# A change to a kernel

A Trainium2 kernel in raw Bass. Each change is traced through the code before it is run; then its result is given, and at the end why.

## The inputs

From the reference program:

~~~python
kernel_name = 'mk_adj_ffn_d4_adj_r2_3319c2'
~~~

The reference program's inputs, by name, type and shape:

~~~text
x: float32 [1354, 128]
adj: float32 [1354, 1354]
L0_gnn_W: float32 [128, 128]
L0_ffn_ln_w: float32 [128]
L0_ffn_ln_b: float32 [128]
L0_ffn_W: float32 [128, 128]
L0_ffn_b: float32 [128]
L1_gnn_W: float32 [128, 128]
L1_gnn_b: float32 [128]
L1_ffn_ln1_w: float32 [128]
L1_ffn_ln2_w: float32 [128]
L1_ffn_wq: float32 [128, 128]
L1_ffn_wk: float32 [64, 128]
L1_ffn_wv: float32 [64, 128]
L1_ffn_wo: float32 [128, 128]
L1_ffn_router_w: float32 [8, 128]
L1_ffn_w1: float32 [8, 341, 128]
L1_ffn_w2: float32 [8, 128, 341]
L1_ffn_w3: float32 [8, 341, 128]
L2_gnn_W: float32 [128]
L2_ffn_router_w1: float32 [128, 64]
L2_ffn_router_b1: float32 [64]
L2_ffn_router_w2: float32 [64, 6]
L2_ffn_router_b2: float32 [6]
L2_ffn_expert_w1: float32 [6, 128, 128]
L2_ffn_expert_b1: float32 [6, 128]
L2_ffn_expert_w2: float32 [6, 128, 128]
L2_ffn_expert_b2: float32 [6, 128]
L2_ffn_expert_w3: float32 [6, 128, 128]
L2_ffn_expert_b3: float32 [6, 128]
L3_gnn_W: float32 [128, 128]
L3_ffn_Wr: float32 [128, 8]
L3_ffn_br: float32 [8]
L3_ffn_W1: float32 [8, 128, 128]
L3_ffn_b1: float32 [8, 128]
L3_ffn_g1: float32 [8, 128]
L3_ffn_be1: float32 [8, 128]
L3_ffn_m1: float32 [8, 128]
L3_ffn_v1: float32 [8, 128]
L3_ffn_W2: float32 [8, 128, 128]
L3_ffn_b2: float32 [8, 128]
L3_ffn_g2: float32 [8, 128]
L3_ffn_be2: float32 [8, 128]
L3_ffn_m2: float32 [8, 128]
L3_ffn_v2: float32 [8, 128]
L3_ffn_Wo: float32 [8, 128, 128]
L3_ffn_bo: float32 [8, 128]
~~~

## The kernel

This version passes the check below. Parts that the changes do not touch are left out, as marked.

~~~python
from contextlib import ExitStack
import numpy as np
import concourse.bass as bass
from concourse import mybir
F32 = mybir.dt.float32
F32R = mybir.dt.float32r
ALU = mybir.AluOpType
ACT = mybir.ActivationFunctionType
AX = mybir.AxisListType
P = 128
T = 1354
NT = -(-T // P)
TP = NT * P
GROUPS = [range(4 * g, min(4 * g + 4, NT)) for g in range(-(-NT // 4))]
NG = len(GROUPS)
WIDTH = [P * len(g) for g in GROUPS]
COLS = [slice(512 * g, 512 * g + WIDTH[g]) for g in range(NG)]
FG = [range(3 * g, min(3 * g + 3, NT)) for g in range(-(-NT // 3))]
NF = len(FG)
FCOLS = [slice(P * g[0], P * (g[-1] + 1)) for g in FG]
EPS_LN = 1e-5
ITERS = 30
HID = 3 * P
EPS_RMS = 1e-6
EPS_BN = 1e-3
E1, E2, E3 = 8, 6, 8
MASKED = -1e30
GAIN = 100.0
HEADS, KV_HEADS, HD = 4, 2, 32
def tile(buf, t):
    return buf[:, t * P:(t + 1) * P]
def recurrent_slots(eng, slot):
    end = ITERS * NF
    def fixed(n):
        slot(lambda c: (n + c) % NF, lambda c: n + c + 1, lambda c: 0 <= n + c < end)
    for n in range(-NF, 0):
        fixed(n)
    with eng.Fori(0, ITERS - 1) as i:
        for k in range(NF):
            slot(lambda c: (k + c) % NF, lambda c: i * NF + (k + c + 1), lambda c: True)
    for n in range(end - NF, end):
        fixed(n)
class Unit:
    def __init__(self, n, at, expert, pair):
        self.n = n
        self.group = at % NG
        self.slot = at // NG % 2
        self.parity = at % 2
        self.expert = expert
        self.pair = pair
def expert_slots(eng, experts, lag, work):
    two = 2 * NG
    total = NG * experts
    def fixed(n):
        work(lambda c: Unit(n + c, n + c, (n + c) // NG, (n + c) // two) if 0 <= n + c < total else None)
    for n in range(two):
        fixed(n)
    with eng.Fori(0, experts // 2 - 2) as i:
        for k in range(two):
            work(lambda c: Unit(i * two + (two + k + c), k + c, i * 2 + (2 + (k + c) // NG), i + (1 + (k + c) // two)))
    for n in range(total - two, total + lag):
        fixed(n)
def wait_count(eng, semaphore, count):
    if not isinstance(count, int) or count > 0:
        eng.wait_ge(semaphore, count)
def build(nc, d, out, adj_lo_dram):
    ctx = ExitStack()
    with ctx:
        def sb(name, shape, dt=F32):
            return ctx.enter_context(nc.sbuf_tensor(name, shape, dt))
        def sem(name):
            return ctx.enter_context(nc.semaphore(name))
# ... lines 73 to 78 left out
        R = [sb(f"work{i}", [P, TP]) for i in range(5)]
        ident = sb("ident", [P, P])
# ... lines 81 to 108 left out
        lg = sb("lg", [P, NT, 8])
        probs = sb("probs", [P, NT, 8])
        first = sb("first", [P, NT, 8])
        second = sb("second", [P, NT, 8])
        score = sb("score", [P, NT, 8])
        wgt = sb("wgt", [P, NT, 8])
        descend = sb("descend", [P, 8])
        rt = sb("rt", [P, 6, NT])
        w_raw = R[0][:, 0:2 * HID]
        w_hi = [sb(f"w_hi{i}", [P, 2 * HID], F32R) for i in range(2)]
        w_lo = [sb(f"w_lo{i}", [P, 2 * HID], F32R) for i in range(2)]
        w2_both = sb("w2_both", [P, 2 * HID])
        w2 = [w2_both[:, HID * i:HID * (i + 1)] for i in range(2)]
        k_scratch = w2_both[0:64, :]
        wcol = [sb(f"wcol{i}", [P, NT]) for i in range(2)]
        pcol = [sb(f"pcol{i}", [P, 4]) for i in range(2)]
        par2 = sb("par2", [P, 4, 8])
        par3 = sb("par3", [P, 4, 8])
# ... lines 127 to 132 left out
        r2_b2 = sb("r2_b2", [P, 8])
# ... lines 134 to 136 left out
        r3_b = sb("r3_b", [P, 8])
        b3 = sb("b3", [8, 2, P])
# ... lines 139 to 151 left out
        PS = [ctx.enter_context(nc.psum_tensor(f"bank{b}", [P, 512], F32)) for b in range(8)]
# ... lines 153 to 180 left out
        s_xup = sem("x_updated")
# ... lines 182 to 220 left out
        s_e = sem("exp_ready")
        s_pv = sem("pv_done")
        s_y = sem("head_output_ready")
        s_yl = sem("head_sums_copied")
        s_wo = sem("attention_projected")
        s_x2 = sem("attention_residual")
        s_lgp = sem("router_product")
        s_lg = sem("logits_shifted")
        s_ex = sem("router_exp")
        s_wgt = sem("expert_weights_ready")
        s_hid = sem("router_hidden_product")
        s_hidc = sem("router_hidden_ready")
        s_m2 = sem("top2_difference")
        s_e2 = sem("top2_exp")
# ... lines 235 to 246 left out
        s_wtc = sem("weights_transposed_copied")
# ... lines 248 to 250 left out
        s_exp = [{k: sem(f"l{n}_{k}") for k in ("even_loaded", "odd_loaded", "w1_hi", "w1_lo", "product1", "hidden1", "product2", "hidden2",
                                                "product3", "column", "accumulated")} for n in (2, 3)]
# ... lines 253 to 257 left out
        QS = [adj_lo[:, h, :] for h in range(HEADS)]
        KS = [adj_lo[:, HEADS + v, :] for v in range(KV_HEADS)]
        QH, QL, KHL = (adj_lo[:, HEADS + KV_HEADS + n, :] for n in range(3))
        VA = R[0][:].rearrange("p (t v c) -> p t v c", v=KV_HEADS, c=2 * HD)
        PT = [R[1][:, 0:512], R[1][:, 512:1024], R[2][:, 0:512]]
        RL = R[2][:, 512:1024]
        YT = R[3]
        MT = R[4][:, 0:512].rearrange("p (t h c) -> p t h c", h=HEADS, c=HD)
        HB = [[R[1 + j][:, 512 * b:512 * b + 512] for j in range(3)] for b in range(2)]
        SB = [R[4][:, 512 * b:512 * b + 512] for b in range(2)]
# ... lines 268 to 270 left out
        def max_pieces(g, h):
            for t in GROUPS[g]:
                for c in range(g + 1):
                    yield t, 512 * c, (512 if c < g else (t - 4 * g + 1) * P), c
        def key_steps(g):
            for kt in range(GROUPS[g][-1] + 1):
                yield kt, max(0, kt - 4 * g) * P
        def keys_before(g, h):
            return sum(HEADS * len(list(key_steps(b))) for b in range(g)) + h * len(list(key_steps(g)))
# ... lines 280 to 322 left out
            def moe_up(e):
                sp.dma_start(w_raw.rearrange("p (a n) -> p a n", a=1), d["moe_w13"][:, bass.ds(e, 1), :]).then_inc(s_raw, 16)
            def moe_down(e, s):
                sp.dma_start(w2[s].rearrange("p (a n) -> p a n", a=1), d["moe_w2"][:, bass.ds(e, 1), :]).then_inc(s_w2[s], 16)
# ... lines 327 to 345 left out
                def load(e, s):
                    sp.dma_start(w2[s].rearrange("p (a n) -> p a n", a=1), d[src][:, bass.ds(e, 1), :]).then_inc(loaded[s], 16)
# ... lines 348 to 358 left out
        def _(pe):
# ... lines 360 to 375 left out
            def aggregate(q, self_loop):
                for g in range(NG):
                    pe.wait_ge(s_hi, NG * aggregate.calls + g + 1)
                    pe.wait_ge(s_lo, NG * aggregate.calls + g + 1)
                    if g < NG - 1:
                        for k in GROUPS[g]:
                            for c in range(NG):
                                tile_product(k, c, k == 0, False)
                            if self_loop:
                                self_product(k)
                for c in range(NG):
                    for k in GROUPS[-1]:
                        last = tile_product(k, c, False, k == NT - 1 and not (self_loop and c == NG - 1))
                    if self_loop and c == NG - 1:
                        for k in GROUPS[-1]:
                            last = self_product(k, stop=k == NT - 1)
                    last.then_inc(s_agg, 1)
                aggregate.calls += 1
            aggregate.calls = 0
            def tile_product(k, c, first, end):
                dst = PS[c][:, 0:WIDTH[c]]
                mm(dst, tile(split_hi, k), adj_hi[:, k, COLS[c]], start=first, stop=False)
                mm(dst, tile(split_hi, k), adj_lo[:, k, COLS[c]], start=False, stop=False)
                return mm(dst, tile(split_lo, k), adj_hi[:, k, COLS[c]], start=False, stop=end)
            def self_product(k, stop=False):
                dst = tile(PS[k // 4], k % 4)
                mm(dst, tile(split_hi, k), ident_r[:], start=False, stop=False)
                return mm(dst, tile(split_lo, k), ident_r[:], start=False, stop=stop)
            def mix(q, w):
                for g in range(NG):
                    pe.wait_ge(s_aggt, NG * q + g + 1)
                    for t in GROUPS[g]:
                        dst = tile(PS[3 + g], t % 4)
                        if w is None:
                            last = nc.tensor.transpose(dst, tile(R[1], t), ident[:])
                        else:
                            last = mm(dst, tile(R[1], t), gnn_w[:, w, :], start=True, stop=True)
                    last.then_inc(s_mix, 1)
# ... lines 414 to 433 left out
            def transpose_operand(n):
                for g in range(NG):
                    pe.wait_ge(s_tin, NG * n + g + 1)
                    for t in GROUPS[g]:
                        last = nc.tensor.transpose(tile(PS[g], t % 4), tile(R[0], t), ident[:])
                    last.then_inc(s_tt, 1)
            def three(dst, a_hi, a_lo, b_hi, b_lo, start=True, stop=True):
                mm(dst, a_hi, b_hi, start=start, stop=False)
                mm(dst, a_hi, b_lo, start=False, stop=False)
                return mm(dst, a_lo, b_hi, start=False, stop=stop)
# ... lines 444 to 465 left out
            def values(n, g, h, step, first_key, last_key):
                kt, o = step
                pe.wait_ge(s_e, n + 1)
                mm(PS[5 + (g * HEADS + h) % 2][0:2 * HD, o:WIDTH[g]], VA[:, kt, h // 2, :], PT[n % 3][:, 0:WIDTH[g] - o],
                   start=first_key, stop=last_key).then_inc(s_pv, 1)
# ... lines 471 to 543 left out
            expert_slots(pe, E1, 1, moe)
            pe.wait_ge(s_reload, 16 * (E1 - 1))
            pe.wait_ge(s_ma, NG * E1)
            aggregate(2, False)
            mix(2, None)
            def bias_term(n, experts):
                pe.wait_ge(s_wgt, n + 1)
                for g in range(NG):
                    for t in GROUPS[g]:
                        last = mm(PS[g][0:experts, (t % 4) * P:(t % 4 + 1) * P], wgt[:, t, 0:experts], ident[:], start=True, stop=True)
                    last.then_inc(s_wt, 1)
                for g in range(NG):
                    pe.wait_ge(s_wtc, NG * n + g + 1)
                    for t in GROUPS[g]:
                        last = mm(tile(PS[3 + g], t % 4), R[3][0:experts, t * P:(t + 1) * P], b3[0:experts, n, :], start=True, stop=True)
                    last.then_inc(s_b3, 1)
            def expert_layer(n, experts):
                sems = s_exp[n]
                def work(unit):
                    one, two, three_ = unit(0), unit(-1), unit(-2)
                    if one:
                        if one.group == 0:
                            pe.wait_ge(sems["w1_lo"], one.expert + 1)
                        three(PS[one.parity][:, 0:WIDTH[one.group]], w_hi[one.slot][:, 0:P], w_lo[one.slot][:, 0:P],
                              split_hi[:, COLS[one.group]], split_lo[:, COLS[one.group]]).then_inc(sems["product1"], 1)
                    if two:
                        pe.wait_ge(sems["hidden1"], two.n + 1)
                        mm(PS[2 + two.parity][:, 0:WIDTH[two.group]], w2[two.slot][:, P:2 * P], HB[two.parity][0][:, 0:WIDTH[two.group]],
                           start=True, stop=True).then_inc(sems["product2"], 1)
                    if three_:
                        pe.wait_ge(sems["hidden2"], three_.n + 1)
                        wait_count(pe, sems["accumulated"], three_.n - 1)
                        for t in GROUPS[three_.group]:
                            last = mm(tile(PS[4 + three_.parity], t % 4), tile(HB[three_.parity][1], t % 4), w2[three_.slot][:, 2 * P:3 * P],
                                      start=True, stop=True)
                        last.then_inc(sems["product3"], 1)
                expert_slots(pe, experts, 2, work)
            transpose_operand(2)
            pe.wait_ge(s_tlo, 3 * NG)
            pe.wait_ge(s_xup, 1)
            pe.wait_ge(s_wlo, 3)
            for g in range(NG):
                three(PS[3 + g][:, 0:WIDTH[g]], r2_hi[:], r2_lo[:], split_hi[:, COLS[g]], split_lo[:, COLS[g]]).then_inc(s_hid, 1)
            for t in range(NT):
                if t % 4 == 0:
                    pe.wait_ge(s_hidc, t // 4 + 1)
                last = mm(PS[6][:, t * 8:t * 8 + E2], R[1][0:64, t * P:(t + 1) * P], r2_w2[0:64, 0:E2], start=True, stop=True)
            last.then_inc(s_lgp, 1)
            bias_term(0, E2)
            pe.wait_ge(s_xup, 2)
            expert_layer(0, E2)
            pe.wait_ge(s_exp[0]["accumulated"], NG * E2)
            aggregate(3, False)
            mix(3, 2)
            transpose_operand(3)
            pe.wait_ge(s_tlo, 4 * NG)
            for t in range(NT):
                last = three(PS[6][:, t * 8:t * 8 + 8], tile(split_hi, t), tile(split_lo, t), r3_hi[:], r3_lo[:])
            last.then_inc(s_lgp, 1)
            bias_term(1, E3)
            pe.wait_ge(s_xup, 4)
            expert_layer(1, E3)
        @block.scalar
        def _(act):
            order = [0]
            def link(ins):
                order[0] += 1
                ins.then_inc(s_act, 1)
                act.wait_ge(s_act, order[0])
            for k in range(NT):
                act.wait_ge(s_adj[k % 4], 16 * (k // 4 + 1))
                nc.scalar.activation(adj_hi[:, k, :], R[k % 4][:], ACT.Copy).then_inc(s_adj_hi, 1)
            act.wait_ge(s_deg_row, 1)
            for g in range(NG):
                ins = nc.scalar.activation(R[4][0:1, COLS[g]], PS[g][0:1, 0:WIDTH[g]], ACT.Copy)
            ins.then_inc(s_deg_sb, 1)
            def hi_part(n):
                for g in range(NG):
                    act.wait_ge(s_feat, NG * n + g + 1)
                    nc.scalar.activation(split_hi[:, COLS[g]], R[0][:, COLS[g]], ACT.Copy).then_inc(s_hi, 1)
            def copy_aggregate(q):
                for g in range(NG):
                    act.wait_ge(s_agg, NG * q + g + 1)
                    if q == 2:
                        ins = nc.scalar.activation(R[1][:, COLS[g]], PS[g][:, 0:WIDTH[g]], ACT.Identity, scale=l2_scale[:, 0:1])
                    else:
                        ins = nc.scalar.activation(R[1][:, COLS[g]], PS[g][:, 0:WIDTH[g]], ACT.Copy)
                    ins.then_inc(s_aggt, 1)
# ... lines 632 to 658 left out
            def squares(n):
                for g in range(NG):
                    if n == 0:
                        act.wait_ge(s_xn, g + 1)
                    else:
                        act.wait_ge(s_x2, g + 1)
                    for t in GROUPS[g]:
                        ins = nc.scalar.activation(tile(R[1], t), tile(xn, t), ACT.Square, accum_out=ssq[:, t:t + 1])
                    ins.then_inc(s_sq3, 1)
            def operand_hi(n):
                for g in range(NG):
                    act.wait_ge(s_tt, NG * n + g + 1)
                    nc.scalar.activation(split_hi[:, COLS[g]], PS[g][:, 0:WIDTH[g]], ACT.Copy).then_inc(s_thi, 1)
# ... lines 672 to 689 left out
            def copy_head(g, h):
                act.wait_ge(s_pv, keys_before(g, h) + len(list(key_steps(g))))
                if h == 0 and g > 0:
                    act.wait_ge(s_y, g)
                bank = PS[5 + (g * HEADS + h) % 2]
                nc.scalar.activation(YT[HD * h:HD * (h + 1), COLS[g]], bank[0:HD, 0:WIDTH[g]], ACT.Copy)
                nc.scalar.activation(RL[HD * h:HD * (h + 1), 0:WIDTH[g]], bank[HD:2 * HD, 0:WIDTH[g]], ACT.Copy).then_inc(s_yl, 1)
# ... lines 697 to 719 left out
            operand_hi(1)
            def router_exp(n):
                act.wait_ge(s_lg, n + 1)
                nc.scalar.activation(probs[:], lg[:], ACT.Exp).then_inc(s_ex, 1)
            router_exp(0)
            nc.scalar.preload_act_table(ACT.Silu)
            def split_moe(s, count):
                act.wait_ge(s_raw, count)
                nc.scalar.activation(w_hi[s][:], w_raw, ACT.Copy, scale=a_ln2[:, 0:1]).then_inc(s_mhi, 1)
            def moe(unit):
                up = unit(0)
                if not up:
                    return
                w = WIDTH[up.group]
                for j in range(3):
                    b = (up.parity + j) % 2
                    act.wait_ge(s_mp, up.n * 3 + (j + 1))
                    nc.scalar.activation(SB[b][:, 0:w], PS[b][:, 0:w], ACT.Silu).then_inc(s_ms, 1)
                if up.group == 1 and unit(NG):
                    split_moe(1 - up.slot, up.expert * 16 + 32)
            split_moe(0, 16)
            expert_slots(act, E1, 0, moe)
            hi_part(2)
            copy_aggregate(2)
            def expert_layer(n, experts):
                sems = s_exp[n]
                def hidden(layer, u):
                    act.wait_ge(sems[f"product{layer}"], u.n + 1)
                    w = WIDTH[u.group]
                    nc.scalar.activation(HB[u.parity][layer - 1][:, 0:w], PS[2 * (layer - 1) + u.parity][:, 0:w], ACT.Relu,
                                         scale=pcol[u.slot][:, 2 * layer - 2:2 * layer - 1],
                                         bias=pcol[u.slot][:, 2 * layer - 1:2 * layer]).then_inc(sems[f"hidden{layer}"], 1)
                def work(unit):
                    one, two, ahead = unit(0), unit(-1), unit(NG)
                    if one:
                        hidden(1, one)
                    if two:
                        hidden(2, two)
                    if one and one.group == 1 and ahead:
                        split_expert(n, ahead.slot, ahead.pair * 16 + 16)
                split_expert(n, 0, 16)
                expert_slots(act, experts, 1, work)
            def split_expert(n, s, count):
                sems = s_exp[n]
                act.wait_ge(sems["odd_loaded" if s else "even_loaded"], count)
                nc.scalar.activation(w_hi[s][:, 0:P], w2[s][:, 0:P], ACT.Copy).then_inc(sems["w1_hi"], 1)
            def transposed_weights(n, experts):
                for g in range(NG):
                    act.wait_ge(s_wt, NG * n + g + 1)
                    nc.scalar.activation(R[3][0:experts, COLS[g]], PS[g][0:experts, 0:WIDTH[g]], ACT.Copy).then_inc(s_wtc, 1)
            operand_hi(2)
            for g in range(NG):
                act.wait_ge(s_hid, g + 1)
                nc.scalar.activation(R[1][:, COLS[g]], PS[3 + g][:, 0:WIDTH[g]], ACT.Relu, bias=r2_b1[:, 0:1]).then_inc(s_hidc, 1)
            router_exp(1)
            act.wait_ge(s_m2, 1)
            nc.scalar.activation(rt[:, 5, :], rt[:, 4, :], ACT.Exp).then_inc(s_e2, 1)
            transposed_weights(0, E2)
            expert_layer(0, E2)
            hi_part(3)
            copy_aggregate(3)
            operand_hi(3)
            router_exp(2)
            transposed_weights(1, E3)
            expert_layer(1, E3)
        @block.gpsimd
        def _(pool):
            order = [0]
            def link(ins):
                order[0] += 1
                ins.then_inc(s_pool, 1)
                pool.wait_ge(s_pool, order[0])
# ... lines 792 to 822 left out
            def slot(place, count, valid):
                if valid(1):
                    g = place(1)
                    c = slice(FG[g][0], FG[g][-1] + 1)
                    pool.wait_ge(s_hv, count(1))
                    nc.gpsimd.tensor_tensor(rs[:, c], mv[:, c, 1], eps_h[:, c], ALU.add).then_inc(s_ve, 1)
                    pool.wait_ge(s_ve, count(1))
                    nc.gpsimd.tensor_tensor(rss[:, c], rs[:, c], power[:, c], ALU.pow).then_inc(s_hr, 1)
                if valid(4):
                    c = FCOLS[place(4)]
                    pool.wait_ge(s_t, count(4))
                    nc.gpsimd.tensor_tensor(R[0][:, c], R[0][:, c], R[1][:, c], ALU.add).then_inc(s_h1, 1)
            recurrent_slots(pool, slot)
            rstd(2)
            def rms(n):
                for g in range(NG):
                    c = slice(GROUPS[g][0], GROUPS[g][-1] + 1)
                    pool.wait_ge(s_sq3, NG * n + g + 1)
                    link(nc.gpsimd.tensor_scalar(ssq[:, c], ssq[:, c], 1 / P, EPS_RMS, ALU.mult, ALU.add))
                    nc.gpsimd.tensor_tensor(rnorm[:, c], ssq[:, c], power[:, c], ALU.pow).then_inc(s_rms, 1)
# ... lines 843 to 854 left out
        def _(dve):
            order = [0]
            def link(ins):
                order[0] += 1
                ins.then_inc(s_dve, 1)
                dve.wait_ge(s_dve, order[0])
            def adj_tile(k):
                dve.wait_ge(s_adj_hi, k + 1)
                nc.vector.tensor_tensor(adj_lo[:, k, :], R[k % 4][:], adj_hi[:, k, :].bitcast(F32), ALU.subtract).then_inc(s_adj_lo, 1)
            def norm_stats(src):
                for g in range(NG):
                    for t in GROUPS[g]:
                        ins = nc.vector.bn_stats(stats[:, t, :], tile(src, t))
                    link(ins)
                    for t in GROUPS[g]:
                        ins = nc.vector.bn_aggr(mv[:, t, :], stats[:, t, :])
                    ins.then_inc(s_var, 1)
            def normalise(dst, n, ready, groups=GROUPS):
                for group in groups:
                    dve.wait_ge(s_rstd, NG * n + group[-1] // 4 + 1)
                    for t in group:
                        ins = nc.vector.tensor_scalar(tile(dst, t), tile(x, t), mv[:, t, 0:1], rss[:, t:t + 1], ALU.subtract, ALU.mult)
                    ins.then_inc(ready, 1)
            def lo_part(n):
                for g in range(NG):
                    dve.wait_ge(s_hi, NG * n + g + 1)
                    nc.vector.tensor_tensor(split_lo[:, COLS[g]], R[0][:, COLS[g]], split_hi[:, COLS[g]].bitcast(F32), ALU.subtract).then_inc(s_lo, 1)
            def operand_lo(n):
                for g in range(NG):
                    dve.wait_ge(s_thi, NG * n + g + 1)
                    nc.vector.tensor_tensor(split_lo[:, COLS[g]], PS[g][:, 0:WIDTH[g]], split_hi[:, COLS[g]].bitcast(F32), ALU.subtract).then_inc(s_tlo, 1)
            def times_rms(n):
                for g in range(NG):
                    dve.wait_ge(s_rms, NG * n + g + 1)
                    for t in GROUPS[g]:
                        ins = nc.vector.tensor_scalar(tile(R[0], t), tile(xn, t), rnorm[:, t:t + 1], None, ALU.mult)
                    ins.then_inc(s_tin, 1)
            def over(small, experts):
                return small.unsqueeze(2).to_broadcast([P, NT, experts])
            def softmax(n, experts, bias):
                dve.wait_ge(s_lgp, n + 1)
                src = PS[6][:, 0:NT * 8].rearrange("p (t e) -> p t e", e=8)[:, :, 0:experts]
                l, p = lg[:, :, 0:experts], probs[:, :, 0:experts]
                if bias is None:
                    link(nc.vector.tensor_copy(l, src))
                else:
                    link(nc.vector.tensor_tensor(l, src, bias[:, 0:experts].unsqueeze(1).to_broadcast([P, NT, experts]), ALU.add))
                link(nc.vector.tensor_reduce(rt[:, 0, :], l, AX.X, ALU.max))
                nc.vector.tensor_tensor(l, l, over(rt[:, 0, :], experts), ALU.subtract).then_inc(s_lg, 1)
                dve.wait_ge(s_ex, n + 1)
                link(nc.vector.tensor_reduce(rt[:, 0, :], p, AX.X, ALU.add))
                link(nc.vector.reciprocal(rt[:, 1, :], rt[:, 0, :]))
                link(nc.vector.tensor_tensor(p, p, over(rt[:, 1, :], experts), ALU.mult))
            def best(onehot, src, experts, value):
                sc = score[:, :, 0:experts]
                link(nc.vector.tensor_reduce(rt[:, value, :], src, AX.X, ALU.max))
                link(nc.vector.tensor_tensor(sc, src, over(rt[:, value, :], experts), ALU.is_equal))
                link(nc.vector.tensor_tensor(sc, sc, descend[:, 0:experts].unsqueeze(1).to_broadcast([P, NT, experts]), ALU.mult))
                link(nc.vector.tensor_reduce(rt[:, 0, :], sc, AX.X, ALU.max))
                link(nc.vector.tensor_tensor(onehot, sc, over(rt[:, 0, :], experts), ALU.is_equal))
            def top2(experts):
                f, s2, l, p = (b[:, :, 0:experts] for b in (first, second, lg, probs))
                best(f, p, experts, 2)
                link(nc.vector.scalar_tensor_tensor(l, f, -2.0, p, ALU.mult, ALU.add))
                best(s2, l, experts, 3)
            def accumulate(dst_bank, s, g):
                for t in GROUPS[g]:
                    ins = nc.vector.scalar_tensor_tensor(tile(x, t), tile(dst_bank, t % 4), wcol[s][:, t:t + 1], tile(x, t), ALU.mult, ALU.add)
                return ins
            def later_layers():
# ... lines 925 to 960 left out
                def divide(g):
                    dve.wait_ge(s_yl, HEADS * (g + 1))
                    link(nc.vector.reciprocal(RL[:, 0:WIDTH[g]], RL[:, 0:WIDTH[g]]))
                    nc.vector.tensor_tensor(YT[:, COLS[g]], YT[:, COLS[g]], RL[:, 0:WIDTH[g]], ALU.mult).then_inc(s_y, 1)
                for kind, g, h, item in schedule:
# ... lines 966 to 970 left out
                    elif kind == "rows":
# ... lines 972 to 980 left out
                        nc.vector.scalar_tensor_tensor(MT[:, 0:nt, :, 1], m_neg[:, 0:n].rearrange("p (t h) -> p t h", h=HEADS), -1.0, hi3,
                                                       ALU.mult, ALU.subtract).then_inc(s_m, 1)
                    elif kind == "key":
                        continue
# ... lines 985 to 990 left out
                for g in range(NG):
                    dve.wait_ge(s_wo, g + 1)
                    nc.vector.tensor_tensor(xn[:, COLS[g]], xn[:, COLS[g]], PS[g][:, 0:WIDTH[g]], ALU.add).then_inc(s_x2, 1)
                dve.wait_ge(s_x2, NG)
                link(nc.vector.tensor_tensor(x[:], x[:], xn[:], ALU.add))
                times_rms(1)
                operand_lo(1)
                softmax(0, E1, None)
                top2(E1)
                link(nc.vector.tensor_tensor(rt[:, 4, :], rt[:, 2, :], rt[:, 3, :], ALU.add))
                link(nc.vector.tensor_scalar(rt[:, 4, :], rt[:, 4, :], 1e-9, None, ALU.add))
                link(nc.vector.reciprocal(rt[:, 5, :], rt[:, 4, :]))
                link(nc.vector.tensor_tensor(wgt[:], first[:], over(rt[:, 2, :], E1), ALU.mult))
                link(nc.vector.tensor_tensor(second[:], second[:], over(rt[:, 3, :], E1), ALU.mult))
                link(nc.vector.tensor_tensor(wgt[:], wgt[:], second[:], ALU.add))
                link(nc.vector.tensor_tensor(wgt[:], wgt[:], over(rt[:, 5, :], E1), ALU.mult))
                def split_moe(s, count):
                    dve.wait_ge(s_mhi, count)
                    nc.vector.scalar_tensor_tensor(w_lo[s][:], w_raw, a_ln2[:, 0:1], w_hi[s][:].bitcast(F32), ALU.mult, ALU.subtract).then_inc(s_mlo, 1)
                def moe(unit):
                    up, down, ahead = unit(0), unit(-1), unit(NG)
                    if up:
# ... lines 1013 to 1020 left out
                    if down:
                        wait_count(dve, s_ma, down.n - 2)
                        if down.group == 0:
                            nc.vector.tensor_copy(wcol[down.slot][:].unsqueeze(2), wgt[:, :, bass.ds(down.expert, 1)]).then_inc(s_wcol, 1)
                            dve.wait_ge(s_wcol, down.expert + 1)
                        dve.wait_ge(s_my, down.n + 1)
                        accumulate(PS[4 + down.parity], down.slot, down.group).then_inc(s_ma, 1)
                split_moe(0, 1)
                expert_slots(dve, E1, 1, moe)
                dve.wait_ge(s_ma, NG * E1)
                norm_stats(x)
                normalise(R[0], 4, s_feat)
                lo_part(2)
                for g in range(NG):
                    dve.wait_ge(s_mix, 2 * NG + g + 1)
                    ins = nc.vector.tensor_tensor(x[:, COLS[g]], x[:, COLS[g]], PS[3 + g][:, 0:WIDTH[g]], ALU.add)
                ins.then_inc(s_xup, 1)
                dve.wait_ge(s_xup, 1)
                def add_bias_term(n):
                    for g in range(NG):
                        dve.wait_ge(s_b3, NG * n + g + 1)
                        ins = nc.vector.tensor_tensor(x[:, COLS[g]], x[:, COLS[g]], PS[3 + g][:, 0:WIDTH[g]], ALU.add)
                    return ins
                def expert_layer(n, experts, par):
                    sems = s_exp[n]
                    def split_expert(e, s):
                        nc.vector.tensor_copy(pcol[s][:].unsqueeze(2), par[:, :, bass.ds(e, 1)])
                        dve.wait_ge(sems["w1_hi"], e + 1)
                        nc.vector.tensor_tensor(w_lo[s][:, 0:P], w2[s][:, 0:P], w_hi[s][:, 0:P].bitcast(F32), ALU.subtract).then_inc(sems["w1_lo"], 1)
                    def work(unit):
                        one, three_, ahead = unit(0), unit(-2), unit(NG)
                        if one and one.group == 1 and ahead:
                            wait_count(dve, sems["hidden2"], one.n - 1)
                            split_expert(ahead.expert, ahead.slot)
                        if three_:
                            wait_count(dve, sems["accumulated"], three_.n - 2)
                            if three_.group == 0:
                                nc.vector.tensor_copy(wcol[three_.slot][:].unsqueeze(2), wgt[:, :, bass.ds(three_.expert, 1)]).then_inc(sems["column"], 1)
                                dve.wait_ge(sems["column"], three_.expert + 1)
                            dve.wait_ge(sems["product3"], three_.n + 1)
                            accumulate(PS[4 + three_.parity], three_.slot, three_.group).then_inc(sems["accumulated"], 1)
                    split_expert(0, 0)
                    expert_slots(dve, experts, 2, work)
                    dve.wait_ge(sems["accumulated"], NG * experts)
                norm_stats(x)
                normalise(R[0], 5, s_tin)
                operand_lo(2)
                softmax(1, E2, r2_b2)
                top2(E2)
                nc.vector.tensor_tensor(rt[:, 4, :], rt[:, 3, :], rt[:, 2, :], ALU.subtract).then_inc(s_m2, 1)
                dve.wait_ge(s_e2, 1)
                link(nc.vector.tensor_scalar(rt[:, 0, :], rt[:, 5, :], 1.0, None, ALU.add))
                link(nc.vector.reciprocal(rt[:, 1, :], rt[:, 0, :]))
                link(nc.vector.tensor_tensor(rt[:, 5, :], rt[:, 5, :], rt[:, 1, :], ALU.mult))
                w = wgt[:, :, 0:E2]
                link(nc.vector.tensor_tensor(w, first[:, :, 0:E2], over(rt[:, 1, :], E2), ALU.mult))
                link(nc.vector.tensor_tensor(second[:, :, 0:E2], second[:, :, 0:E2], over(rt[:, 5, :], E2), ALU.mult))
                nc.vector.tensor_tensor(w, w, second[:, :, 0:E2], ALU.add).then_inc(s_wgt, 1)
                dve.wait_ge(s_wgt, 1)
                add_bias_term(0).then_inc(s_xup, 1)
                dve.wait_ge(s_xup, 2)
                expert_layer(0, E2, par2)
                norm_stats(x)
                normalise(R[0], 6, s_feat)
                lo_part(3)
                for g in range(NG):
                    dve.wait_ge(s_mix, 3 * NG + g + 1)
                    for t in GROUPS[g]:
                        ins = nc.vector.scalar_tensor_tensor(tile(x, t), tile(PS[3 + g], t % 4), sinv[:, t:t + 1], tile(x, t), ALU.mult, ALU.add)
                ins.then_inc(s_xup, 1)
                dve.wait_ge(s_xup, 3)
                dve.wait_ge(s_bnr, 2)
                for k in range(2):
                    link(nc.vector.tensor_tensor(par3[:, 2 * k, :], bn[:, 5 * k, :], bn[:, 5 * k + 3, :], ALU.mult))
# ... lines 1095 to 1097 left out
                norm_stats(x)
                normalise(R[0], 7, s_tin)
                operand_lo(3)
                softmax(2, E3, r3_b)
                nc.vector.tensor_copy(wgt[:], probs[:]).then_inc(s_wgt, 1)
                dve.wait_ge(s_wgt, 2)
                add_bias_term(1).then_inc(s_xup, 1)
                dve.wait_ge(s_xup, 4)
                expert_layer(1, E3, par3)
            dve.wait_ge(s_consts, 1)
            nc.vector.tensor_copy(ones_r[:], ones[:]).then_inc(s_consts, 1)
            dve.wait_ge(s_small, 5 * 16)
# ... lines 1110 to 1182 left out
        def _(sp):
            sp.wait_ge(s_final, 1)
            full = NT - 1
            sp.dma_start(out[0:full * P, :].rearrange("(t p) c -> p t c", p=P),
                         x[:, 0:full * P].rearrange("p (t c) -> p t c", c=P)).then_inc(s_out, 16)
            sp.dma_start(out[full * P:T, :], x[0:T - full * P, full * P:]).then_inc(s_out, 16)
            sp.wait_ge(s_out, 32)
def kernel(**inputs):
# ... lines 1191 to 1194 left out
    def rep(v):
        return np.broadcast_to(v, (P,) + v.shape)
# ... lines 1197 to 1216 left out
    arrays["cos"] = np.tile(np.cos(emb).T, (P // HD, 1)).astype(f32)
    arrays["sin"] = np.tile(np.sin(emb).T * sign, (P // HD, 1)).astype(f32)
    def rotated(w):
        return w.reshape(-1, 2, HD // 2, P)[:, ::-1].reshape(w.shape)
# ... lines 1221 to 1240 left out
    def layers3(w1, w2, w3):
        return np.concatenate([w.transpose(1, 0, 2) for w in (w1, w2, w3)], axis=2)
    def columns(v, n=8):
        full = np.zeros((P, n), f32)
        full[:, :v.shape[0]] = v.T
        return full
# ... lines 1247 to 1271 left out
    for name, v in arrays.items():
        sent[f"in_{name}"] = np.ascontiguousarray(v)
        d[name] = nc.dram_tensor(f"in_{name}", v.shape, F32, kind="ExternalInput").ap()
    out = nc.dram_tensor("out_x", (T, P), F32, kind="ExternalOutput").ap()
    adj_lo_dram = nc.dram_tensor("adj_lo_store", (P, NT, TP), F32).ap()
# ... lines 1277 to 1280 left out
~~~

## The check

Each version is built for the chip and then run in the instruction-level simulator with its race detector on. The run must end, and the outputs must be finite and agree with the reference within bounds. A version can fail by a data race, a semaphore race, a deadlock, NaN or inf, wrong values, a read of memory that it has not written, or a refusal by the build. The simulator fills memory that was never written with NaN and refuses most reads of bytes that still belong to an earlier tile.

## Change 1, to the kernel above

~~~diff
--- before.py
+++ after.py
@@ -48,13 +48,15 @@
         self.parity = at % 2
         self.expert = expert
         self.pair = pair
-def expert_slots(eng, experts, lag, work):
+def expert_slots(eng, experts, lag, work, after=None):
     two = 2 * NG
     total = NG * experts
     def fixed(n):
         work(lambda c: Unit(n + c, n + c, (n + c) // NG, (n + c) // two) if 0 <= n + c < total else None)
     for n in range(two):
         fixed(n)
+        if after and n in after:
+            after[n]()
     with eng.Fori(0, experts // 2 - 2) as i:
         for k in range(two):
             work(lambda c: Unit(i * two + (two + k + c), k + c, i * 2 + (2 + (k + c) // NG), i + (1 + (k + c) // two)))
@@ -221,6 +223,7 @@
         s_e = sem("exp_ready")
         s_pv = sem("pv_done")
         s_y = sem("head_output_ready")
+        s_badd = sem("bias_terms_added")
         s_yl = sem("head_sums_copied")
         s_wo = sem("attention_projected")
         s_x2 = sem("attention_residual")
@@ -546,17 +549,27 @@
             pe.wait_ge(s_ma, NG * E1)
             aggregate(2, False)
             mix(2, None)
-            def bias_term(n, experts):
-                pe.wait_ge(s_wgt, n + 1)
-                for g in range(NG):
+            def bias_slots(n, experts):
+                def transposed(g):
+                    pe.wait_ge(s_wgt, n + 1)
+                    if g > 0:
+                        pe.wait_ge(s_wtc, NG * n + g)
                     for t in GROUPS[g]:
-                        last = mm(PS[g][0:experts, (t % 4) * P:(t % 4 + 1) * P], wgt[:, t, 0:experts], ident[:], start=True, stop=True)
+                        last = mm(PS[7][0:experts, (t % 4) * P:(t % 4 + 1) * P], wgt[:, t, 0:experts], ident[:], start=True, stop=True)
                     last.then_inc(s_wt, 1)
-                for g in range(NG):
+                def product(g):
                     pe.wait_ge(s_wtc, NG * n + g + 1)
+                    if g > 0:
+                        pe.wait_ge(s_badd, NG * n + g)
                     for t in GROUPS[g]:
-                        last = mm(tile(PS[3 + g], t % 4), R[3][0:experts, t * P:(t + 1) * P], b3[0:experts, n, :], start=True, stop=True)
+                        last = mm(tile(PS[6], t % 4), R[3][0:experts, t * P:(t + 1) * P], b3[0:experts, n, :], start=True, stop=True)
                     last.then_inc(s_b3, 1)
+                def after_slot(m):
+                    if m >= 3:
+                        product(m - 3)
+                    if m <= 4:
+                        transposed(m - 2)
+                return {m: (lambda m=m: after_slot(m)) for m in range(2, 6)}
             def expert_layer(n, experts):
                 sems = s_exp[n]
                 def work(unit):
@@ -577,7 +590,7 @@
                             last = mm(tile(PS[4 + three_.parity], t % 4), tile(HB[three_.parity][1], t % 4), w2[three_.slot][:, 2 * P:3 * P],
                                       start=True, stop=True)
                         last.then_inc(sems["product3"], 1)
-                expert_slots(pe, experts, 2, work)
+                expert_slots(pe, experts, 2, work, bias_slots(n, experts))
             transpose_operand(2)
             pe.wait_ge(s_tlo, 3 * NG)
             pe.wait_ge(s_xup, 1)
@@ -589,8 +602,6 @@
                     pe.wait_ge(s_hidc, t // 4 + 1)
                 last = mm(PS[6][:, t * 8:t * 8 + E2], R[1][0:64, t * P:(t + 1) * P], r2_w2[0:64, 0:E2], start=True, stop=True)
             last.then_inc(s_lgp, 1)
-            bias_term(0, E2)
-            pe.wait_ge(s_xup, 2)
             expert_layer(0, E2)
             pe.wait_ge(s_exp[0]["accumulated"], NG * E2)
             aggregate(3, False)
@@ -600,8 +611,6 @@
             for t in range(NT):
                 last = three(PS[6][:, t * 8:t * 8 + 8], tile(split_hi, t), tile(split_lo, t), r3_hi[:], r3_lo[:])
             last.then_inc(s_lgp, 1)
-            bias_term(1, E3)
-            pe.wait_ge(s_xup, 4)
             expert_layer(1, E3)
         @block.scalar
         def _(act):
@@ -721,8 +730,6 @@
             def router_exp(n):
                 act.wait_ge(s_lg, n + 1)
                 nc.scalar.activation(probs[:], lg[:], ACT.Exp).then_inc(s_ex, 1)
-            router_exp(0)
-            nc.scalar.preload_act_table(ACT.Silu)
             def split_moe(s, count):
                 act.wait_ge(s_raw, count)
                 nc.scalar.activation(w_hi[s][:], w_raw, ACT.Copy, scale=a_ln2[:, 0:1]).then_inc(s_mhi, 1)
@@ -738,10 +745,12 @@
                 if up.group == 1 and unit(NG):
                     split_moe(1 - up.slot, up.expert * 16 + 32)
             split_moe(0, 16)
+            router_exp(0)
+            nc.scalar.preload_act_table(ACT.Silu)
             expert_slots(act, E1, 0, moe)
             hi_part(2)
             copy_aggregate(2)
-            def expert_layer(n, experts):
+            def expert_layer(n, experts, after):
                 sems = s_exp[n]
                 def hidden(layer, u):
                     act.wait_ge(sems[f"product{layer}"], u.n + 1)
@@ -757,31 +766,32 @@
                         hidden(2, two)
                     if one and one.group == 1 and ahead:
                         split_expert(n, ahead.slot, ahead.pair * 16 + 16)
-                split_expert(n, 0, 16)
-                expert_slots(act, experts, 1, work)
+                expert_slots(act, experts, 1, work, after)
             def split_expert(n, s, count):
                 sems = s_exp[n]
                 act.wait_ge(sems["odd_loaded" if s else "even_loaded"], count)
                 nc.scalar.activation(w_hi[s][:, 0:P], w2[s][:, 0:P], ACT.Copy).then_inc(sems["w1_hi"], 1)
             def transposed_weights(n, experts):
-                for g in range(NG):
+                def copy(g):
                     act.wait_ge(s_wt, NG * n + g + 1)
-                    nc.scalar.activation(R[3][0:experts, COLS[g]], PS[g][0:experts, 0:WIDTH[g]], ACT.Copy).then_inc(s_wtc, 1)
+                    nc.scalar.activation(R[3][0:experts, COLS[g]], PS[7][0:experts, 0:WIDTH[g]], ACT.Copy).then_inc(s_wtc, 1)
+                return {2 + g: (lambda g=g: copy(g)) for g in range(NG)}
             operand_hi(2)
+            split_expert(0, 0, 16)
             for g in range(NG):
                 act.wait_ge(s_hid, g + 1)
                 nc.scalar.activation(R[1][:, COLS[g]], PS[3 + g][:, 0:WIDTH[g]], ACT.Relu, bias=r2_b1[:, 0:1]).then_inc(s_hidc, 1)
             router_exp(1)
-            act.wait_ge(s_m2, 1)
-            nc.scalar.activation(rt[:, 5, :], rt[:, 4, :], ACT.Exp).then_inc(s_e2, 1)
-            transposed_weights(0, E2)
-            expert_layer(0, E2)
+            def second_exp():
+                act.wait_ge(s_m2, 1)
+                nc.scalar.activation(rt[:, 5, :], rt[:, 4, :], ACT.Exp).then_inc(s_e2, 1)
+            expert_layer(0, E2, {0: second_exp, **transposed_weights(0, E2)})
             hi_part(3)
             copy_aggregate(3)
             operand_hi(3)
+            split_expert(1, 0, 16)
             router_exp(2)
-            transposed_weights(1, E3)
-            expert_layer(1, E3)
+            expert_layer(1, E3, transposed_weights(1, E3))
         @block.gpsimd
         def _(pool):
             order = [0]
@@ -891,16 +901,18 @@
                     ins.then_inc(s_tin, 1)
             def over(small, experts):
                 return small.unsqueeze(2).to_broadcast([P, NT, experts])
-            def softmax(n, experts, bias):
+            def softmax_begin(n, experts, bias):
                 dve.wait_ge(s_lgp, n + 1)
                 src = PS[6][:, 0:NT * 8].rearrange("p (t e) -> p t e", e=8)[:, :, 0:experts]
-                l, p = lg[:, :, 0:experts], probs[:, :, 0:experts]
+                l = lg[:, :, 0:experts]
                 if bias is None:
                     link(nc.vector.tensor_copy(l, src))
                 else:
                     link(nc.vector.tensor_tensor(l, src, bias[:, 0:experts].unsqueeze(1).to_broadcast([P, NT, experts]), ALU.add))
                 link(nc.vector.tensor_reduce(rt[:, 0, :], l, AX.X, ALU.max))
                 nc.vector.tensor_tensor(l, l, over(rt[:, 0, :], experts), ALU.subtract).then_inc(s_lg, 1)
+            def softmax_end(n, experts):
+                p = probs[:, :, 0:experts]
                 dve.wait_ge(s_ex, n + 1)
                 link(nc.vector.tensor_reduce(rt[:, 0, :], p, AX.X, ALU.add))
                 link(nc.vector.reciprocal(rt[:, 1, :], rt[:, 0, :]))
@@ -995,15 +1007,6 @@
                 link(nc.vector.tensor_tensor(x[:], x[:], xn[:], ALU.add))
                 times_rms(1)
                 operand_lo(1)
-                softmax(0, E1, None)
-                top2(E1)
-                link(nc.vector.tensor_tensor(rt[:, 4, :], rt[:, 2, :], rt[:, 3, :], ALU.add))
-                link(nc.vector.tensor_scalar(rt[:, 4, :], rt[:, 4, :], 1e-9, None, ALU.add))
-                link(nc.vector.reciprocal(rt[:, 5, :], rt[:, 4, :]))
-                link(nc.vector.tensor_tensor(wgt[:], first[:], over(rt[:, 2, :], E1), ALU.mult))
-                link(nc.vector.tensor_tensor(second[:], second[:], over(rt[:, 3, :], E1), ALU.mult))
-                link(nc.vector.tensor_tensor(wgt[:], wgt[:], second[:], ALU.add))
-                link(nc.vector.tensor_tensor(wgt[:], wgt[:], over(rt[:, 5, :], E1), ALU.mult))
                 def split_moe(s, count):
                     dve.wait_ge(s_mhi, count)
                     nc.vector.scalar_tensor_tensor(w_lo[s][:], w_raw, a_ln2[:, 0:1], w_hi[s][:].bitcast(F32), ALU.mult, ALU.subtract).then_inc(s_mlo, 1)
@@ -1025,8 +1028,19 @@
                             dve.wait_ge(s_wcol, down.expert + 1)
                         dve.wait_ge(s_my, down.n + 1)
                         accumulate(PS[4 + down.parity], down.slot, down.group).then_inc(s_ma, 1)
+                def route():
+                    softmax_end(0, E1)
+                    top2(E1)
+                    link(nc.vector.tensor_tensor(rt[:, 4, :], rt[:, 2, :], rt[:, 3, :], ALU.add))
+                    link(nc.vector.tensor_scalar(rt[:, 4, :], rt[:, 4, :], 1e-9, None, ALU.add))
+                    link(nc.vector.reciprocal(rt[:, 5, :], rt[:, 4, :]))
+                    link(nc.vector.tensor_tensor(wgt[:], first[:], over(rt[:, 2, :], E1), ALU.mult))
+                    link(nc.vector.tensor_tensor(second[:], second[:], over(rt[:, 3, :], E1), ALU.mult))
+                    link(nc.vector.tensor_tensor(wgt[:], wgt[:], second[:], ALU.add))
+                    link(nc.vector.tensor_tensor(wgt[:], wgt[:], over(rt[:, 5, :], E1), ALU.mult))
                 split_moe(0, 1)
-                expert_slots(dve, E1, 1, moe)
+                softmax_begin(0, E1, None)
+                expert_slots(dve, E1, 1, moe, {0: route})
                 dve.wait_ge(s_ma, NG * E1)
                 norm_stats(x)
                 normalise(R[0], 4, s_feat)
@@ -1037,21 +1051,24 @@
                 ins.then_inc(s_xup, 1)
                 dve.wait_ge(s_xup, 1)
                 def add_bias_term(n):
-                    for g in range(NG):
+                    def add(g):
+                        dve.wait_ge(s_exp[n]["accumulated"], g + 2)
                         dve.wait_ge(s_b3, NG * n + g + 1)
-                        ins = nc.vector.tensor_tensor(x[:, COLS[g]], x[:, COLS[g]], PS[3 + g][:, 0:WIDTH[g]], ALU.add)
-                    return ins
-                def expert_layer(n, experts, par):
+                        nc.vector.tensor_tensor(x[:, COLS[g]], x[:, COLS[g]], PS[6][:, 0:WIDTH[g]], ALU.add).then_inc(s_badd, 1)
+                        dve.wait_ge(s_badd, NG * n + g + 1)
+                    return {3 + g: (lambda g=g: add(g)) for g in range(NG)}
+                def split_expert(n, par, e, s):
                     sems = s_exp[n]
-                    def split_expert(e, s):
-                        nc.vector.tensor_copy(pcol[s][:].unsqueeze(2), par[:, :, bass.ds(e, 1)])
-                        dve.wait_ge(sems["w1_hi"], e + 1)
-                        nc.vector.tensor_tensor(w_lo[s][:, 0:P], w2[s][:, 0:P], w_hi[s][:, 0:P].bitcast(F32), ALU.subtract).then_inc(sems["w1_lo"], 1)
+                    nc.vector.tensor_copy(pcol[s][:].unsqueeze(2), par[:, :, bass.ds(e, 1)])
+                    dve.wait_ge(sems["w1_hi"], e + 1)
+                    nc.vector.tensor_tensor(w_lo[s][:, 0:P], w2[s][:, 0:P], w_hi[s][:, 0:P].bitcast(F32), ALU.subtract).then_inc(sems["w1_lo"], 1)
+                def expert_layer(n, experts, par, after):
+                    sems = s_exp[n]
                     def work(unit):
                         one, three_, ahead = unit(0), unit(-2), unit(NG)
                         if one and one.group == 1 and ahead:
                             wait_count(dve, sems["hidden2"], one.n - 1)
-                            split_expert(ahead.expert, ahead.slot)
+                            split_expert(n, par, ahead.expert, ahead.slot)
                         if three_:
                             wait_count(dve, sems["accumulated"], three_.n - 2)
                             if three_.group == 0:
@@ -1059,27 +1076,28 @@
                                 dve.wait_ge(sems["column"], three_.expert + 1)
                             dve.wait_ge(sems["product3"], three_.n + 1)
                             accumulate(PS[4 + three_.parity], three_.slot, three_.group).then_inc(sems["accumulated"], 1)
-                    split_expert(0, 0)
-                    expert_slots(dve, experts, 2, work)
+                    expert_slots(dve, experts, 2, work, after)
                     dve.wait_ge(sems["accumulated"], NG * experts)
                 norm_stats(x)
                 normalise(R[0], 5, s_tin)
                 operand_lo(2)
-                softmax(1, E2, r2_b2)
-                top2(E2)
-                nc.vector.tensor_tensor(rt[:, 4, :], rt[:, 3, :], rt[:, 2, :], ALU.subtract).then_inc(s_m2, 1)
-                dve.wait_ge(s_e2, 1)
-                link(nc.vector.tensor_scalar(rt[:, 0, :], rt[:, 5, :], 1.0, None, ALU.add))
-                link(nc.vector.reciprocal(rt[:, 1, :], rt[:, 0, :]))
-                link(nc.vector.tensor_tensor(rt[:, 5, :], rt[:, 5, :], rt[:, 1, :], ALU.mult))
-                w = wgt[:, :, 0:E2]
-                link(nc.vector.tensor_tensor(w, first[:, :, 0:E2], over(rt[:, 1, :], E2), ALU.mult))
-                link(nc.vector.tensor_tensor(second[:, :, 0:E2], second[:, :, 0:E2], over(rt[:, 5, :], E2), ALU.mult))
-                nc.vector.tensor_tensor(w, w, second[:, :, 0:E2], ALU.add).then_inc(s_wgt, 1)
-                dve.wait_ge(s_wgt, 1)
-                add_bias_term(0).then_inc(s_xup, 1)
-                dve.wait_ge(s_xup, 2)
-                expert_layer(0, E2, par2)
+                split_expert(0, par2, 0, 0)
+                softmax_begin(1, E2, r2_b2)
+                def best_two():
+                    softmax_end(1, E2)
+                    top2(E2)
+                    nc.vector.tensor_tensor(rt[:, 4, :], rt[:, 3, :], rt[:, 2, :], ALU.subtract).then_inc(s_m2, 1)
+                def weigh_two():
+                    dve.wait_ge(s_e2, 1)
+                    link(nc.vector.tensor_scalar(rt[:, 0, :], rt[:, 5, :], 1.0, None, ALU.add))
+                    link(nc.vector.reciprocal(rt[:, 1, :], rt[:, 0, :]))
+                    link(nc.vector.tensor_tensor(rt[:, 5, :], rt[:, 5, :], rt[:, 1, :], ALU.mult))
+                    w = wgt[:, :, 0:E2]
+                    link(nc.vector.tensor_tensor(w, first[:, :, 0:E2], over(rt[:, 1, :], E2), ALU.mult))
+                    link(nc.vector.tensor_tensor(second[:, :, 0:E2], second[:, :, 0:E2], over(rt[:, 5, :], E2), ALU.mult))
+                    nc.vector.tensor_tensor(w, w, second[:, :, 0:E2], ALU.add).then_inc(s_wgt, 1)
+                    dve.wait_ge(s_wgt, 1)
+                expert_layer(0, E2, par2, {0: best_two, 1: weigh_two, **add_bias_term(0)})
                 norm_stats(x)
                 normalise(R[0], 6, s_feat)
                 lo_part(3)
@@ -1098,12 +1116,13 @@
                 norm_stats(x)
                 normalise(R[0], 7, s_tin)
                 operand_lo(3)
-                softmax(2, E3, r3_b)
-                nc.vector.tensor_copy(wgt[:], probs[:]).then_inc(s_wgt, 1)
-                dve.wait_ge(s_wgt, 2)
-                add_bias_term(1).then_inc(s_xup, 1)
-                dve.wait_ge(s_xup, 4)
-                expert_layer(1, E3, par3)
+                split_expert(1, par3, 0, 0)
+                softmax_begin(2, E3, r3_b)
+                def weigh_all():
+                    softmax_end(2, E3)
+                    nc.vector.tensor_copy(wgt[:], probs[:]).then_inc(s_wgt, 1)
+                    dve.wait_ge(s_wgt, 2)
+                expert_layer(1, E3, par3, {0: weigh_all, **add_bias_term(1)})
             dve.wait_ge(s_consts, 1)
             nc.vector.tensor_copy(ones_r[:], ones[:]).then_inc(s_consts, 1)
             dve.wait_ge(s_small, 5 * 16)
~~~

### Trace

1. Hunks, in order.
- `expert_slots` gains `after`, called after slot n in the first six slots only (`two = 2 * NG`).
- New semaphore `s_badd`.
- PE: `bias_term` becomes `bias_slots`, with transposes in PS[7], products in PS[6], and waits on `s_wgt`, `s_wtc`, `s_badd`. `expert_layer` passes it on.
- PE loses `pe.wait_ge(s_xup, 2)`, `pe.wait_ge(s_xup, 4)` and both `bias_term` calls.
- ACT: `router_exp(0)` moves behind `split_moe(0, 16)`; `split_expert(n, 0, 16)` moves ahead of the router exponentials; `second_exp` and the PS[7] copies into R[3] become hooks.
- DVE: `softmax` is split into `softmax_begin` and `softmax_end`; `route` is a hook after MoE slot 0; `add_bias_term` becomes hooks 3..5 that increment `s_badd`; `split_expert` is lifted out; `best_two`, `weigh_two` and `weigh_all` are hooks.
- DVE loses both `add_bias_term(...).then_inc(s_xup, 1)` and the waits for 2 and 4.

2. Constants. NT = 11, GROUPS = 0..3, 4..7, 8..10, NG = 3, WIDTH = 512, 512, 384, two = 6. E2 = 6 gives 18 units and E3 = 8 gives 24. Hooks 0..5 all lie within `range(two)`, so every key fires once.

3. MoE start: can the moved exponential lock up? ACT runs `split_moe(0, 16)`, then waits `s_lg` 1. DVE waits `s_mhi` 1, does its split, then `softmax_begin` waits `s_lgp` 1 and increments `s_lg`. ACT's Exp then raises `s_ex`. DVE slot 0 comes before `route`, so `s_ex` is consumed later, and nothing in the printed part waits backwards. The PE moe body and the DVE moe slot are partly left out, so whether MoE touches PS[6] before the logits are read cannot be settled here. `wgt` is first read through `down` at slot 1, after `route`, whose last op is linked.

4. E2 entry: does PE overwrite banks still in use once `s_xup` 2 is gone? product1 writes PS[0] and PS[1]. Their readers from `transpose_operand(2)` are `operand_hi` and `operand_lo`, covered by `pe.wait_ge(s_tlo, 3 * NG)`. PS[3..5] held the hidden router products, read by ACT with `s_hidc`; PE waits up to 3 at t = 8, before product2 or product3. Their earlier mix(2) readers are covered by `pe.wait_ge(s_xup, 1)`. Closed.

5. HB[0][0] is R[1][:, 0:512], still the operand of the router logit matmuls. ACT writes it only after product1 reaches 1, and that matmul follows the logit matmuls on PE. The Trainium skill states that matmuls complete in program order on TensorE, so the reads are over. Closed.

6. PS[6] holds logits, then bias products. `product(0)` waits `s_wtc` 1, which follows `s_wt` 1, which follows `s_wgt` 1, which follows `softmax_begin` on DVE. PS[7] is rewritten by `transposed(1)` after `s_wtc` 1, and `transposed(2)` after `s_wtc` 2. PS[6] is rewritten by `product(1)` after `s_badd` 1, and `product(2)` after 2. Each bank therefore has one user at a time. For n = 1 the thresholds are 3 + g, matching three increments in layer 0. Closed.

7. Slot order in E2, run by hand.
- Slot 0: PE product1 unit 0; ACT hidden1 unit 0, then `second_exp` waits `s_m2`. DVE slot 0 is empty, and `best_two` needs `s_ex` 2, which ACT issued before its layer. `s_m2` becomes 1.
- Slot 1: ACT hidden1 unit 1, hidden2 unit 0, then `split_expert` for slot 1 (unit 1 has group 1 and ahead = unit 4). DVE `wait_count(hidden2, 0)` is no wait; it waits `w1_hi` 2, given by ACT in this slot. Then `weigh_two` waits `s_e2` 1, already issued, and raises `s_wgt` to 1.
- Slot 2: PE product3 unit 0, then `transposed(0)`. ACT copies. DVE writes wcol and accumulates unit 0, making `accumulated` 1.
- Slot 3: PE product3 unit 1, `product(0)`, `transposed(1)`. DVE accumulates unit 1 to 2, then `add(0)` waits `accumulated` 2 and `s_b3` 1; both come.
- Slot 4: PE product3 unit 2 waits `accumulated` 1, then `product(1)` waits `s_wtc` 2 and `s_badd` 1. `add(1)` waits 3, reached by unit 2.
- Slot 5: product3 unit 3 waits 2; `product(2)` waits `s_badd` 2; `add(2)` waits 4, reached by unit 3.
No cycle here. x columns are ordered too, since `add` waits its own `s_badd` before later accumulations.

8. Middle trip and tail of E2: the `Fori` has one trip, units 6..11, with no hooks; fixed units 12..19 drain to `accumulated` 18. PE then passes `pe.wait_ge(s_exp[0]["accumulated"], NG * E2)` and starts `aggregate(3, False)` and `mix(3, 2)`.

9. Does every remaining `s_xup` wait still have its increments? Passing code, printed increments on `s_xup`: after mix 2 (1), after `add_bias_term(0)` (2), after mix 3 (3), after `add_bias_term(1)` (4). The waits are 1, 2, 3, 4, in step.
After the change both bias increments are gone: the hooks increment `s_badd` instead. Remaining: after mix 2 (1) and after mix 3 (2).

10. Which waits remain? PE's wait for 1 is met. DVE's wait for 1 is met. The mix 3 block reads `ins.then_inc(s_xup, 1)` then `dve.wait_ge(s_xup, 3)`, then `dve.wait_ge(s_bnr, 2)`. Is that wait edited? The hunk at -1059,27 ends at old line 1085 with `lo_part(3)`, and the next starts at 1098 with `norm_stats(x)`. The numbering offset is +18 on both sides of this gap, so the block between is untouched.
The semaphore is 2 there and the wait asks for 3. The increments at 1 and 3 in the passing code stand directly before equal waits, which leaves no room for an extra unseen increment unless those waits were idle.

11. Consequence: DVE stalls at that wait. It never writes the next `R[0]` or raises `s_tin`, so PE stalls in `transpose_operand(3)`, ACT in `operand_hi(3)`, and the final output never arrives. No other engine's printed code adds to `s_xup`. The hang follows on every schedule.

12. Remaining E3 places: `split_expert(1, par3, 0, 0)` writes pcol[0] after layer 0 fully accumulated, and `weigh_all` raises `s_wgt` to 2 before `transposed(0)` needs it. These would be sound, but are not reached.

13. Weighing: the bank reuse and hook order close on printed waits; a MoE bank clash in unseen lines is only possible. The unmet `dve.wait_ge(s_xup, 3)`, with only two increments left, is certain. The forecast is a deadlock on DVE after mix 3.

Verdict before the run: it deadlocks (chance of passing: 4 in 100).

### Result

The version deadlocked.

~~~text
DeadlockException: Deadlock detected!
simulate(): machine quiescent with 58 timeline(s) still parked — deadlock:
  core 0 I-2742: parked on SemWait { wait: SyncWait { sync_type: semaphore, id: 144, ant_name: Some("to_transpose_ready"), wait_mode: sem_ge_imm, wait_value: Some(10), wait_reg: None }, receive_overhead_ns: 29 }
  core 0 I-2762: parked
~~~

## Trying a fix

Steps 9 to 11 found this fault: `dve.wait_ge(s_xup, 3)` against two increments. The message's `to_transpose_ready` at 10 is likely `s_tin` in `transpose_operand(3)`, since NG * 3 + 1 = 10. The repair must ask for 2; the other printed `s_xup` waits ask for 1.

~~~diff
--- before.py
+++ after.py
@@ -1107,5 +1107,5 @@
                         ins = nc.vector.scalar_tensor_tensor(tile(x, t), tile(PS[3 + g], t % 4), sinv[:, t:t + 1], tile(x, t), ALU.mult, ALU.add)
                 ins.then_inc(s_xup, 1)
-                dve.wait_ge(s_xup, 3)
+                dve.wait_ge(s_xup, 2)
                 dve.wait_ge(s_bnr, 2)
                 for k in range(2):
~~~

The increment after mix 3 is the second on `s_xup`, so a wait for 2 still covers the last write of `x` before `norm_stats(x)` and is met. The E3 layer now runs for the first time; its printed counts on `s_badd`, `s_wtc`, `s_b3` and `s_wgt` agree. The risk left is a wait on `s_xup` in a left-out line, or a fault in E3 or after it that the deadlock hid. Chance of passing: 90 in 100.

The patched version passed the check.

The run confirms that 2 is a count `s_xup` reaches, and that the E3 layer and its hooks finish under the check; the patched version was not run on a chip. The patch cures the fault, adds no order beyond the last `x` update of mix 3, and gives up no part of the change. Pairing `to_transpose_ready` with `s_tin` rests on a left-out declaration. No other printed `s_xup` wait needs mending.

## Why change 1 failed

The rule, that a `wait_ge` on a value no increment can reach never ends, comes from the code. Before the change, `add_bias_term(0).then_inc(s_xup, 1)` was the increment that made 3 reachable at the mix 3 block. A chip would hang as well by the same arithmetic; not run.

The trace in hindsight. The forecast was right, for the real cause. Steps 9 to 11 decided it: they recount the increments against the waits, show that the mix 3 block lies outside the hunks, and predict the stall in `transpose_operand(3)`, which the message's `to_transpose_ready` at 10 fits. Step 3 left open whether MoE touches PS[6], resting on left-out lines. The patched version keeps that code and passed, so the checker met no such clash, and a pass says nothing about a chip. Step 12's view of the last expert layer, not reached in the failing run, fits that pass too. Step 8 is loose in one detail that changes nothing: 12..19 are slots, and the last unit of that layer is 17.

To carry over. When a change removes increments from a counting semaphore, or moves them to another, recount every wait left on the old semaphore, including those outside the edited hunks.
